# A change to a kernel

A Trainium2 kernel in Tile for eight cores. Each change is traced through the code before it is run; then its result is given, and at the end why.

## The inputs

From the reference program:

~~~python
kernel_name = 'mk_vit_tower_d1_tok_img1024_r4_361add'
~~~

The reference program's inputs, by name, type and shape, before any split over the cores:

~~~text
x: bfloat16 [16, 1, 1024, 256]
L0_tok_W1: bfloat16 [256, 128]
L0_tok_b1: bfloat16 [128]
L0_tok_W2: bfloat16 [128, 1]
L0_tok_b2: bfloat16 [1]
L0_attn_W_k: bfloat16 [256, 256]
L0_attn_W_v: bfloat16 [256, 256]
L0_attn_W_q: bfloat16 [256, 256]
L0_ffn_W1: bfloat16 [8, 1024, 256]
L0_ffn_b1: bfloat16 [8, 1024]
L0_ffn_W2: bfloat16 [8, 256, 1024]
L0_ffn_b2: bfloat16 [8, 256]
~~~

## The kernel

This version passes the check below.

~~~python
import concourse.bass as bass
import concourse.tile as tile
from concourse import mybir
from concourse.libnrt import PhysicalAddress, get_dma_mask_from_physical, logical_to_physical_core_id
from concourse.masks import make_identity
F32 = mybir.dt.float32
BF = mybir.dt.bfloat16
AF = mybir.ActivationFunctionType
OP = mybir.AluOpType
ET = mybir.EngineType
T = 16
D = 256
NH = 16
HW = 1024
def input_shard_spec():
    c = ("core_a", "core_b", "hbm")
    return {
        "x": (None, None, c, None),
        "L0_ffn_W1": (c, None, None),
        "L0_ffn_b1": (c, None),
        "L0_ffn_W2": (c, None, None),
        "L0_ffn_b2": (c, None),
    }
def kernel(tc, ins, outs):
    nc = tc.nc
    x = ins["x"]
    out = outs[0]
    PE, ACT, DVE, POOL = nc.tensor, nc.scalar, nc.vector, nc.gpsimd
    BATCHES = [(0, 3), (3, 6), (6, 9), (9, 11), (11, 12), (12, 13), (13, 14), (14, 15), (15, 16)]
    GROUPS = [(0, 2), (2, 4), (4, 6), (6, 8), (8, 10), (10, 12), (12, 14), (14, 15), (15, 16)]
    from contextlib import ExitStack
    with ExitStack() as es:
        es.enter_context(nc.allow_low_precision(reason="bf16 state and activations"))
        cp = es.enter_context(tc.sbuf_pool(name="const", bufs=1))
        sp = es.enter_context(tc.sbuf_pool(name="state", bufs=2))
        wp = es.enter_context(tc.sbuf_pool(name="work", bufs=2))
        xs = cp.tile([128, T, D], BF, name="xs")
        xv = x[:, 0, :, :].rearrange("t b d -> b t d")
        wn = cp.tile([128, 3, 2, D], BF, name="wn")
        w1 = cp.tile([128, 8, D], BF, name="w1")
        w2 = cp.tile([128, 2, 1024], BF, name="w2")
        b1 = cp.tile([128, 8], BF, name="b1")
        b2 = cp.tile([1, D], BF, name="b2")
        def ldx(eng, i):
            eng.dma_start(out=xs[:, 4 * i:4 * i + 4, :], in_=xv[:, 4 * i:4 * i + 4, :])
        def ldw(eng, i):
            nm = ("L0_attn_W_k", "L0_attn_W_q", "L0_attn_W_v")[i]
            eng.dma_start(out=wn[:, i], in_=ins[nm][:, :].rearrange("(c p) d -> p c d", p=128))
        ident = cp.tile([128, 128], BF, name="ident")
        nident = cp.tile([128, 128], BF, name="nident")
        eps = cp.tile([128, 1], F32, name="eps")
        sel = cp.tile([128, 128], BF, name="sel")
        mhalf = cp.tile([128, 4], F32, name="mhalf")
        scr = cp.tile([128, 1], F32, name="scr")
        wT = cp.tile([128, 2, 3 * D], BF, name="wT")
        xnT = cp.tile([128, 2, T * 128], BF, name="xnT")
        cdiag = cp.tile([128, 128], BF, name="cdiag")
        coff = cp.tile([128, 128], BF, name="coff")
        dg = cp.tile([128, T, 128], BF, name="dg")
        sd = cp.tile([128, T], F32, name="sd")
        wr = cp.tile([128, 2, 3 * D], BF, name="wr")
        qs = cp.tile([128, T, D], BF, name="qs")
        kn = cp.tile([128, T, D], BF, name="kn")
        mg = cp.tile([128, 3 * D], BF, name="mg")
        mall = cp.tile([128, 8, 3 * D], BF, name="mall")
        ybuf = cp.tile([128, T, D], BF, name="ybuf")
        xT = ybuf[:].rearrange("p t d -> p (t d)").rearrange("p (k b) -> p k b", k=2)
        recv = cp.tile([128, 7, T, D], BF, name="recv")
        hbuf = cp.tile([128, T, D], BF, name="hbuf")
        st = cp.tile([128, T, 6], F32, name="st")
        mv = cp.tile([128, T, 2], F32, name="mv")
        rs = cp.tile([128, T], F32, name="rs")
        ks = cp.tile([128, T, 32], F32, name="ks")
        st2 = cp.tile([128, T, 6], F32, name="st2")
        mv2 = cp.tile([128, T, 2], F32, name="mv2")
        ve2 = cp.tile([128, T], F32, name="ve2")
        rs2 = cp.tile([128, T], F32, name="rs2")
        nb2 = cp.tile([128, T], F32, name="nb2")
        w2T = cp.tile([128, 8, D], BF, name="w2T")
        kb = cp.tile([128, T, D], BF, name="kb")
        kr = cp.tile([128, T, 32], BF, name="kr")
        clo = cp.tile([1, D], BF, name="clo")
        groups = [list(range(8))]
        es.enter_context(tc.manual_schedule(engines={ET.PE, ET.Activation, ET.DVE, ET.Pool}))
        for i in range(2):
            nc.sync.dma_start(out=xs[:, 2 * i:2 * i + 2, :], in_=xv[:, 2 * i:2 * i + 2, :])
        ldw(nc.scalar, 0)
        ldx(nc.scalar, 1)
        ldw(nc.sync, 2)
        ldw(nc.sync, 1)
        ldx(nc.sync, 2)
        ldx(nc.sync, 3)
        nc.sync.dma_start(out=w2[:], in_=ins["L0_ffn_W2"][0].rearrange("(c p) o -> p c o", p=128))
        nc.sync.dma_start(out=w1[:], in_=ins["L0_ffn_W1"][0].rearrange("(c p) d -> p c d", p=128))
        nc.sync.dma_start(out=b1[:], in_=ins["L0_ffn_b1"][0].rearrange("(c p) -> p c", p=128))
        nc.sync.dma_start(out=b2[:], in_=ins["L0_ffn_b2"][:, :])
        DVE.memset(eps[:], 1e-5)
        ACT.activation(scr[:], eps[:], AF.Sqrt)
        make_identity(nc, ident[:])
        DVE.tensor_scalar(nident[:], ident[:], -1.0, None, OP.mult)
        POOL.memset(coff[:], -1.0 / D)
        DVE.tensor_tensor(cdiag[:], ident[:], coff[:], OP.add)
        POOL.memset(sel[:], 0.0)
        POOL.memset(sel[0:2, :], 1.0)
        POOL.memset(mhalf[:], -0.5)
        POOL.memset(mg[:, 2 * D:], 0.0)
        def recipk(b):
            kf = ks[:, 4 * b:4 * b + 4, :].rearrange("p t n -> p (t n)")
            DVE.scalar_tensor_tensor(ks[:, 4 * b:4 * b + 4, :], sd[:, 4 * b:4 * b + 4].unsqueeze(2).broadcast_to([128, 4, 32]), 1e-6, ks[:, 4 * b:4 * b + 4, :], OP.mult, OP.add)
            DVE.reciprocal(kr[:, 4 * b:4 * b + 4, :].rearrange("p t n -> p (t n)"), kf)
        def knmul(b):
            DVE.tensor_tensor(
                kn[:, 4 * b:4 * b + 4, :].rearrange("p t (c j n) -> p (t c) j n", c=2, j=8),
                kb[:, 4 * b:4 * b + 4, :].rearrange("p t (c j n) -> p (t c) j n", c=2, j=8),
                kr[:, 4 * b:4 * b + 4, :].rearrange("p t (c n) -> p (t c) n", c=2).unsqueeze(2).broadcast_to([128, 8, 8, NH]),
                OP.mult)
        def diag(t, eng):
            if eng is POOL:
                POOL.tensor_tensor(dg[:, t, :], ident[:], rs[:, t:t + 1].broadcast_to([128, 128]), OP.mult)
            else:
                DVE.tensor_scalar(dg[:, t, :], ident[:], rs[:, t:t + 1], None, OP.mult)
        def strans(u, pt):
            for i in range(2):
                t = 2 * u + i
                for kc in range(2):
                    PE.matmul(pt[:, i, kc, :], xs[:, t, kc * 128:(kc + 1) * 128], dg[:, t, :], start=(i == 0 and kc == 0), stop=True, skip_group_check=True)
        def scopy(u, pt, eng):
            o_ = xnT[:, :, 2 * u * 128:(2 * u + 2) * 128].rearrange("p k (i b) -> p i k b", i=2)
            (ACT.copy if eng is ACT else DVE.tensor_copy)(o_, pt)
        p1 = es.enter_context(tc.psum_pool(name="p1", bufs=1))
        def bank(name):
            return p1.tile([128, 512], F32, name=name)
        rot = {"a": 0, "b": 0}
        ROT = {"a": ("A0", "A1", "z"), "b": ("sqp", "qp", "pt", "dps0")}
        def rbank(r):
            rot[r] += 1
            return bank(ROT[r][(rot[r] - 1) % len(ROT[r])])
        def bfv(t):
            return t[:].bitcast(BF)
        if True:
            POOLSQ = (0, 1, 3, 5)
            ACTSQ = (2, 4, 6, 7)
            pks = {}
            sqs = {}
            wps = {}
            def wtr(m):
                wps[m] = bfv(rbank("a"))[:, 0:512].rearrange("p (a c b) -> p a c b", a=2, c=2)
                for kc in range(2):
                    for c in range(2):
                        PE.transpose(wps[m][:, kc, c, :], wn[:, m, c, kc * 128:(kc + 1) * 128], ident[:])
            def wcp(m, kc, eng):
                o_ = wr[:, kc, m * D:(m + 1) * D].rearrange("p (c j n) -> p c j n", c=2, j=8)
                i_ = wps[m][:, kc].rearrange("p c (n j) -> p c j n", j=8)
                (ACT.copy if eng is ACT else DVE.tensor_copy)(o_, i_)
            def wcen(m):
                p = rbank("b")[:].rearrange("p (a c) -> p a c", a=2)
                for kc in range(2):
                    for k2 in range(2):
                        PE.matmul(p[:, kc, :], (cdiag if k2 == kc else coff)[:], wr[:, k2, m * D:(m + 1) * D], start=k2 == 0, stop=k2 == 1)
                wps[m] = p
            def wfin(m):
                ACT.copy(wT[:, :, m * D:(m + 1) * D], wps[m])
            def m_trans0(nm, u):
                p = bfv(bank(nm)).rearrange("p (u c h i) -> p u c h i", u=2, c=2, h=2)
                for v in range(2):
                    for c in range(2):
                        for hc in range(2):
                            PE.transpose(p[:, v, c, hc, :], w2[:, hc, (2 * (u + v) + c) * 128:(2 * (u + v) + c + 1) * 128], ident[:])
                wps[10 + u] = p
            def m_tcopy(u):
                v = u % 2
                ACT.copy(w2T[:, 2 * u:2 * u + 2, :].rearrange("p c (h o) -> p c h o", h=2), wps[10 + u - v][:, v])
            def stats(u):
                for t in (2 * u, 2 * u + 1):
                    DVE.bn_stats(st[:, t, :], xs[:, t, :])
            def aggr(u):
                for t in (2 * u, 2 * u + 1):
                    DVE.bn_aggr(mv[:, t, :], st[:, t, :])
            def stdv(b):
                ACT.activation(sd[:, 4 * b:4 * b + 4], mv[:, 4 * b:4 * b + 4, 1], AF.Sqrt, bias=eps[:, 0:1])
            pts0 = {}
            def xtr(u):
                pts0[u] = bfv(rbank("a"))[:, 0:512].rearrange("p (a c b) -> p a c b", a=2, c=2)
                for i in range(2):
                    for kc in range(2):
                        PE.transpose(pts0[u][:, i, kc, :], xs[:, 2 * u + i, kc * 128:(kc + 1) * 128], ident[:])
            def xcp(u, eng):
                o_ = xT[:, :, 2 * u * 128:(2 * u + 2) * 128].rearrange("p k (i b) -> p i k b", i=2)
                (ACT.copy if eng is ACT else DVE.tensor_copy)(o_, pts0[u])
            def kproj(u):
                pk = rbank("b")[:].rearrange("p (a c) -> p a c", a=2)
                for i in range(2):
                    t = 2 * u + i
                    for kc in range(2):
                        PE.matmul(pk[:, i, :], xT[:, kc, t * 128:(t + 1) * 128], wT[:, kc, 0:D], start=kc == 0, stop=kc == 1)
                pks[u] = pk
            def kcopy(u):
                ACT.copy(kb[:, 2 * u:2 * u + 2, :], pks[u])
                sqs[u] = hbuf[:, 2 * u:2 * u + 2, :]
                kv = kb[:, 2 * u:2 * u + 2, :]
                if u in ACTSQ:
                    ACT.activation(sqs[u], pks[u], AF.Square)
                else:
                    if u in POOLSQ:
                        POOL.tensor_tensor(sqs[u], kv, kv, OP.mult)
            def dsq(u):
                kv = kb[:, 2 * u:2 * u + 2, :]
                DVE.tensor_tensor(sqs[u], kv, kv, OP.mult)
            kps = {}
            def kred(b):
                kp = rbank("a")[:, 0:128]
                for i in range(2):
                    sv = sqs[2 * b + i].rearrange("p t (c j n) -> p j t c n", c=2, j=8)
                    for j in range(8):
                        PE.matmul(kp[:, i * 64:(i + 1) * 64].rearrange("p (t c n) -> p t c n", t=2, c=2), ident[:], sv[:, j], start=j == 0 and i == 0, stop=j == 7, skip_group_check=True)
                kps[b] = kp
            def ksqrt(b):
                ACT.activation(ks[:, 4 * b:4 * b + 4, :].rearrange("p t n -> p (t n)"), kps[b], AF.Sqrt)
            warm = bank("dps1")
            def fill2(n):
                w = bank("A0")
                for i in range(n):
                    PE.matmul(w[:, 0:128], ident[:], nident[:], start=True, stop=True, skip_group_check=True)
            def fill(n):
                for i in range(n):
                    PE.matmul(warm[:, 0:128], ident[:], nident[:], start=True, stop=True, skip_group_check=True)
            fill(14)
            xtr(0)
            stats(0)
            xcp(0, DVE)
            wtr(0)
            wcp(0, 0, ACT)
            wcp(0, 1, DVE)
            xtr(1)
            fill(2)
            xcp(1, DVE)
            wcen(0)
            wfin(0)
            aggr(0)
            xtr(2)
            xcp(2, DVE)
            wtr(2)
            wcp(2, 0, ACT)
            wcp(2, 1, ACT)
            kproj(0)
            kcopy(0)
            stats(1)
            for u in range(1, 8):
                if u + 2 < 8:
                    xtr(u + 2)
                    xcp(u + 2, DVE)
                if u == 2:
                    wtr(1)
                    aggr(1)
                if u == 3:
                    wcen(2)
                    wcp(1, 0, ACT)
                    wcp(1, 1, ACT)
                    stdv(0)
                kproj(u)
                kcopy(u)
                if u == 3:
                    wfin(2)
                if u == 5:
                    wcen(1)
                    wfin(1)
                    kred(0)
                    aggr(2)
                    aggr(3)
                    DVE.reciprocal(rs[:, 0:4], sd[:, 0:4])
                    diag(0, DVE)
                    diag(1, DVE)
                if u <= 4:
                    stats(u + 1)
                if u == 6:
                    stdv(1)
                    ksqrt(0)
            strans0 = rbank("b")[:].rearrange("p (i k b) -> p i k b", i=2, k=2)
            strans(0, strans0)
            kred(1)
            recipk(0)
            scopy(0, strans0, DVE)
            ksqrt(1)
            DVE.reciprocal(rs[:, 4:8], sd[:, 4:8])
            aggr(4)
            aggr(5)
            knmul(0)
            kred(2)
            ksqrt(2)
            stdv(2)
            for t in range(2, 8):
                diag(t, POOL)
            kred(3)
            ksqrt(3)
            DVE.reciprocal(rs[:, 8:12], sd[:, 8:12])
            for t in range(8, 12):
                diag(t, POOL)
        S = [None, None]
        Q = {}
        dps = {}
        def bj(ap):
            return ap.rearrange("p (j n) -> p j n", j=8).unsqueeze(2).broadcast_to([128, 8, 8, NH])
        def v4(ap):
            return ap.rearrange("p (j i n) -> p j i n", j=8, i=8)
        def vproj(t):
            for h in range(2):
                d = bank(f"dps{h}")[:, 0:128]
                for kc in range(2):
                    PE.matmul(d, xnT[:, kc, t * 128:(t + 1) * 128], wT[:, kc, 2 * D + h * 128:2 * D + (h + 1) * 128], start=kc == 0, stop=(kc == 1 and t == 0), skip_group_check=True)
                dps[t, h] = d
        qp = {}
        def qproj(u):
            p = bank("qp")[:].rearrange("p (a c) -> p a c", a=2)
            for i in range(2):
                t = 2 * u + i
                for kc in range(2):
                    PE.matmul(p[:, i, :], xnT[:, kc, t * 128:(t + 1) * 128], wT[:, kc, D:2 * D], start=kc == 0, stop=kc == 1)
            qp[u] = p
        def qcopy(u):
            ACT.copy(qs[:, 2 * u:2 * u + 2, :], qp[u])
        sqp = {}
        sls = {}
        def qred(t, h):
            if h == 0:
                sqp[t] = bank("sqp")[:, 0:D]
            for j in range(8):
                PE.matmul(sqp[t][:, h * 128:(h + 1) * 128], ident[:], Q[t, h][:, j * 128:(j + 1) * 128], start=(h == 0 and j == 0), stop=j == 7, skip_group_check=True)
        def silu(t):
            sl = wp.tile([128, D], BF, name="sl")
            sc = wp.tile([128, D], BF, name="sc")
            src = sqp[t].rearrange("p (c i n) -> p c i n", c=2, i=8)
            ACT.activation(sl[:].rearrange("p (c n i) -> p c i n", c=2, i=8), src, AF.Silu)
            ACT.copy(sc[:].rearrange("p (c n i) -> p c i n", c=2, i=8), src)
            sls[t] = (sl, sc)
        os_ = {}
        def post_o(t):
            os_[t] = wp.tile([128, D], BF, name="o")
            DVE.tensor_tensor(os_[t][:], sls[t][0][:], sls[t][1][:], OP.mult)
        def post_h(t):
            DVE.tensor_tensor(hbuf[:, t, :], os_[t][:], xs[:, t, :], OP.add)
        def post_s(t):
            DVE.bn_stats(st2[:, t, :], hbuf[:, t, :])
        def post_a(t):
            DVE.bn_aggr(mv2[:, t, :], st2[:, t, :])
        def group_of(t):
            for (a, b) in GROUPS:
                if a <= t < b:
                    return a, b
        def post_v(t):
            a, b = group_of(t)
            if t == b - 1:
                DVE.tensor_scalar(ve2[:, a:b], mv2[:, a:b, 1], 1e-5, None, OP.add)
                power(a, b)
        def post_n(t):
            a, b = group_of(t)
            if t == a:
                DVE.scalar_tensor_tensor(nb2[:, a:b], mv2[:, a:b, 0], -1.0, rs2[:, a:b], OP.mult, OP.mult)
        def power(a, b):
            POOL.tensor_tensor(rs2[:, a:b], ve2[:, a:b], mhalf[:, 0:b - a], OP.pow)
        def power4():
            POOL.tensor_tensor(rs[:, 12:16], sd[:, 12:16], mhalf[:], OP.pow)
        hns = {}
        pts = {}
        hTs = {}
        zs = {}
        def hnorm(t, eng):
            hn = wp.tile([128, D], BF, name="hn")
            if eng is DVE:
                DVE.tensor_scalar(hn[:], hbuf[:, t, :], mv2[:, t, 0:1], rs2[:, t:t + 1], OP.subtract, OP.mult)
            else:
                ACT.activation(hn[:], hbuf[:, t, :], AF.Identity, bias=nb2[:, t:t + 1], scale=rs2[:, t:t + 1])
            hns[t] = hn
        def htrans(t):
            pt = bfv(bank("pt")).rearrange("p (a k b) -> p a k b", a=4, k=2)
            for kc in range(2):
                PE.transpose(pt[:, 0, kc, :], hns[t][:, kc * 128:(kc + 1) * 128], ident[:])
            pts[t] = pt
        def hcopy(t):
            hT = wp.tile([128, 2, 128], BF, name="hT")
            ACT.copy(hT[:], pts[t][:, 0])
            hTs[t] = hT
        def zmm(t):
            g = t // 2
            z = bank("z")[:, 0:D]
            PE.matmul(z, ident[:], hbuf[:, t, :], start=True, stop=False)
            PE.matmul(z, sel[:], mall[:, g, 2 * D:], start=False, stop=False)
            for kc in range(2):
                PE.matmul(z, hTs[t][:, kc, :], mall[:, g, kc * D:(kc + 1) * D], start=False, stop=kc == 1)
            zs[t] = z
        def ycopy(t):
            ACT.copy(ybuf[:, t, :], zs[t])
        P = {}
        U = {}
        dd = {}
        A = {}
        def mulP(t, h):
            P[h] = wp.tile([128, HW], BF, name=f"P{h}", bufs=1)
            for c in range(2):
                r = slice(c * 512, (c + 1) * 512)
                k = kn[:, t, h * 128 + c * 64:h * 128 + (c + 1) * 64].rearrange("p (j n) -> p j n", j=4).unsqueeze(2).broadcast_to([128, 4, 8, NH])
                DVE.tensor_tensor(P[h][:, r].rearrange("p (j i n) -> p j i n", j=4, i=8), S[h][:, r].rearrange("p (j i n) -> p j i n", j=4, i=8), k, OP.mult)
        def red(t, h):
            for j in range(8):
                PE.matmul(dps[t, h], nident[:], P[h][:, j * 128:(j + 1) * 128], start=False, stop=j == 7, skip_group_check=True)
        def delta(t, h):
            dd[h] = wp.tile([128, 128], BF, name=f"d{h}")
            ACT.copy(dd[h][:], dps[t, h])
        def mulU(t, h):
            U[h] = wp.tile([128, HW], BF, name=f"U{h}")
            DVE.tensor_tensor(
                v4(U[h][:]), dd[h][:].rearrange("p (i n) -> p i n", i=8).unsqueeze(1).broadcast_to([128, 8, 8, NH]),
                bj(kn[:, t, h * 128:(h + 1) * 128]), OP.mult)
        def addS():
            for c in range(2):
                A[0, c] = bank(f"A{c}")
                PE.matmul(A[0, c][:], ident[:], S[0][:, c * 512:(c + 1) * 512], start=True, stop=False)
        def addU():
            for c in range(2):
                PE.matmul(A[0, c][:], ident[:], U[0][:, c * 512:(c + 1) * 512], start=False, stop=True)
        def addV():
            A[1] = wp.tile([128, HW], BF, name="A1")
            DVE.tensor_tensor(A[1][:], S[1][:], U[1][:], OP.add)
        def tanh(t, h):
            Sn = sp.tile([128, HW], BF, name=f"S{h}", bufs=3)
            if t == 0:
                ACT.activation(Sn[:], U[h][:], AF.Tanh)
            elif h == 0:
                for c in range(2):
                    ACT.activation(Sn[:, c * 512:(c + 1) * 512], A[0, c][:], AF.Tanh)
            else:
                for c in range(2):
                    ACT.activation(Sn[:, c * 512:(c + 1) * 512], A[1][:, c * 512:(c + 1) * 512], AF.Tanh)
            S[h] = Ss[t, h] = Sn
        Ss = {}
        def mulQ(t, h, eng):
            Q[t, h] = wp.tile([128, HW], BF, name=f"Q{h}", bufs=3)
            eng.tensor_tensor(v4(Q[t, h][:]), v4(Ss[t, h][:]), bj(qs[:, t, h * 128:(h + 1) * 128]), OP.mult)
        mp = {}
        def m_mm(hc):
            mp[hc] = bank("z")
            for c in range(8):
                PE.matmul(mp[hc][:, 0:D], w1[:, c, hc * 128:(hc + 1) * 128], w2T[:, c, :], start=c == 0, stop=c == 7)
        def m_copy(hc):
            ACT.copy(mg[:, hc * D:(hc + 1) * D], mp[hc][:, 0:D])
        def m_bias():
            mp["b"] = mp[0][0:1, D:]
            for c in range(8):
                PE.matmul(mp["b"], b1[:, c:c + 1], w2T[:, c, :], start=c == 0, stop=False)
            PE.matmul(mp["b"], ident[0:1, 0:1], b2[:], start=False, stop=True)
        def m_bhi():
            ACT.copy(mg[0:1, 2 * D:], mp["b"])
        def m_blo():
            PE.matmul(mp["b"], nident[0:1, 0:1], mg[0:1, 2 * D:], start=False, stop=True, skip_group_check=True)
        def m_blc():
            ACT.copy(clo[:], mp["b"])
            nc.sync.dma_start(out=mg[1:2, 2 * D:], in_=clo[:])
        with tc.collective(replica_groups=groups, shared_outs=[mall[:], recv[:]], sems=1 + len(BATCHES)) as cc:
            def m_send():
                cc.remote_dma_broadcast_einops(mall[:], mg[:], remote_sem=cc.sems[0], repeat="R p f -> S p R f")
                cc.wait_inc(cc.sems[0], 16, acquire=[mall[:]])
            def send(bi):
                t0, t1 = BATCHES[bi]
                sem = cc.sems[1 + bi]
                for arm in tc.SwitchCoreId([ET.Pool, ET.SP], n=256):
                    rank = arm.logical % 8
                    node = arm.node_id_4
                    base = arm.logical - rank
                    phys = [logical_to_physical_core_id(base + r, node) for r in range(8)]
                    if rank != 0:
                        dst = PhysicalAddress.from_phys(phys[0])
                        cc.remote_dma(
                            recv[:, rank - 1, t0:t1, :], ybuf[:, t0:t1, :], remote_sem=sem,
                            pid=dst.pnc, routing_id=dst.rid,
                            dma_engine_mask=get_dma_mask_from_physical(phys[rank], phys[0]))
                    else:
                        inc = sum(bin(get_dma_mask_from_physical(phys[r], phys[0])).count("1") for r in range(1, 8))
                        cc.wait_inc(sem, inc, acquire=[recv[:, :, t0:t1, :]])
                        ov = out[t0:t1].rearrange("t b d -> b t d")
                        nc.sync.dma_start(out=ov[0:128], in_=ybuf[:, t0:t1, :])
                        for t in range(t0, t1):
                            nc.sync.dma_start(out=out[t, 128:].rearrange("(r p) d -> p r d", p=128), in_=recv[:, :, t, :])
            done = [0]
            QDVE = (9,)
            def do_y(u):
                ycopy(u)
                if u == BATCHES[done[0]][1] - 1:
                    send(done[0])
                    done[0] += 1
            def m_all(f, *a):
                return lambda: f(*a)
            pxs = {}
            def early_pe(t):
                pxs[t + 1] = bank("pt")[:].rearrange("p (i k b) -> p i k b", i=2, k=2)
                strans(t + 1, pxs[t + 1])
                if t > 0:
                    qproj(t)
            EARLY_ACT = {
                0: [m_all(m_tcopy, 2), m_all(m_tcopy, 3)],
                1: [m_all(m_tcopy, 0), m_all(m_tcopy, 1)],
                2: [m_all(m_copy, 0), m_all(m_bhi), m_all(m_blo), m_all(m_blc)],
                3: [m_all(m_copy, 1)],
            }
            EARLY_PE = {
                2: [m_all(m_mm, 0), m_all(m_bias)],
                3: [m_all(m_mm, 1)],
            }
            vproj(0)
            qproj(0)
            m_trans0("sqp", 2)
            m_trans0("z", 0)
            fill2(20)
            for t in range(T):
                last = t == T - 1
                hn_t, hc_t, y_t = t - 5, t - 6, t - 6
                if t > 0:
                    mulP(t, 0)
                    red(t, 0)
                if t >= 3:
                    post_a(t - 3)
                if hn_t >= 0:
                    post_n(hn_t)
                if hc_t >= 0:
                    htrans(hc_t)
                if t > 0:
                    mulP(t, 1)
                    red(t, 1)
                    addS()
                if t >= 3:
                    post_v(t - 3)
                if t >= 2:
                    silu(t - 2)
                delta(t, 0)
                if hc_t >= 0:
                    hcopy(hc_t)
                if hn_t >= 0:
                    hnorm(hn_t, ACT)
                delta(t, 1)
                if t == 0:
                    qcopy(0)
                    ACT.activation(scr[:], eps[:], AF.Silu)
                if y_t >= 1:
                    do_y(y_t - 1)
                if t >= 2:
                    post_o(t - 2)
                mulU(t, 0)
                if t >= 2:
                    post_h(t - 2)
                mulU(t, 1)
                if t <= 6:
                    early_pe(t)
                if t == 7:
                    qproj(7)
                if t > 0:
                    addU()
                for f in EARLY_PE.get(t, ()):
                    f()
                if t > 0:
                    addV()
                if t - 1 in QDVE:
                    mulQ(t - 1, 1, DVE)
                if t >= 2:
                    post_s(t - 2)
                if t == 0:
                    stats(6)
                if t == 2:
                    stats(7)
                    aggr(6)
                    aggr(7)
                    DVE.tensor_scalar(sd[:, 12:16], mv[:, 12:16, 1], 1e-5, None, OP.add)
                if t == 5:
                    DVE.tensor_tensor(sd[:, 12:16], sd[:, 12:16], rs[:, 12:16], OP.mult)
                if t in (1, 3, 5):
                    recipk((t + 1) // 2)
                if t in (2, 4, 6):
                    knmul(t // 2)
                tanh(t, 0)
                tanh(t, 1)
                if t <= 6:
                    scopy(t + 1, pxs[t + 1], ACT)
                if 1 <= t <= 7:
                    qcopy(t)
                for f in EARLY_ACT.get(t, ()):
                    f()
                if t == 4:
                    m_send()
                    power4()
                    for t_ in range(12, 16):
                        diag(t_, POOL)
                mulQ(t, 0, DVE if last else POOL)
                if t not in QDVE:
                    mulQ(t, 1, DVE if last else POOL)
                if hc_t >= 0:
                    zmm(hc_t)
                if t + 1 < T:
                    vproj(t + 1)
                if t >= 1:
                    qred(t - 1, 0)
                    qred(t - 1, 1)
            htrans(10)
            post_a(13)
            post_v(13)
            hnorm(11, DVE)
            silu(14)
            do_y(9)
            hcopy(10)
            zmm(10)
            htrans(11)
            post_o(14)
            post_h(14)
            qred(15, 0)
            qred(15, 1)
            post_s(14)
            do_y(10)
            hcopy(11)
            zmm(11)
            post_a(14)
            silu(15)
            post_v(14)
            hnorm(12, DVE)
            htrans(12)
            post_o(15)
            post_h(15)
            hnorm(13, DVE)
            post_s(15)
            hcopy(12)
            do_y(11)
            post_a(15)
            zmm(12)
            post_v(15)
            htrans(13)
            hnorm(14, DVE)
            hcopy(13)
            do_y(12)
            zmm(13)
            htrans(14)
            hnorm(15, DVE)
            hcopy(14)
            do_y(13)
            zmm(14)
            htrans(15)
            hcopy(15)
            do_y(14)
            zmm(15)
            do_y(15)
~~~

## The check

Each version is built for the chip and then run in the instruction-level simulator with its race detector on. The run must end, and the outputs must be finite and agree with the reference within bounds. A version can fail by a data race, a semaphore race, a deadlock, NaN or inf, wrong values, a read of memory that it has not written, or a refusal by the build. The simulator fills memory that was never written with NaN and refuses most reads of bytes that still belong to an earlier tile. Tile gives a tile its slot at its first write; tiles of one tag take their slots in the order in which the code first writes them, while other ready work may be reordered; a deadlock over slots is found when the kernel is built. The race detector takes semaphore waits and drains, with what follows from them, as order. Queue order serves between TensorE's matmuls and transposes, except in the row-tile case below; on another engine it does not order a compute instruction's write after an earlier compute instruction's read, whatever the distance. It also counts as data races, when nothing orders them, two engines on one PSUM bank and 32-partition quadrant, reads included; two matmuls from different row tiles of one tiling mode into one bank and quadrant; and two Pool instructions in which different Q7 cores both read or both write the same 16 partitions, the cores being counted from each operand's start partition. A wait on an engine's compute instruction covers its earlier compute instructions. Most reads of SBUF or PSUM bytes last written under another tensor's name are refused, padding included.

## Change 1, to the kernel above

~~~diff
--- before.py
+++ after.py
@@ -139,7 +139,7 @@
             return t[:].bitcast(BF)
         if True:
             POOLSQ = (0, 1, 3, 5)
-            ACTSQ = (2, 4, 6, 7)
+            ACTSQ = (2, 4)
             pks = {}
             sqs = {}
             wps = {}
@@ -167,9 +167,9 @@
                         for hc in range(2):
                             PE.transpose(p[:, v, c, hc, :], w2[:, hc, (2 * (u + v) + c) * 128:(2 * (u + v) + c + 1) * 128], ident[:])
                 wps[10 + u] = p
-            def m_tcopy(u):
+            def m_tcopy(u, eng=None):
                 v = u % 2
-                ACT.copy(w2T[:, 2 * u:2 * u + 2, :].rearrange("p c (h o) -> p c h o", h=2), wps[10 + u - v][:, v])
+                (DVE.tensor_copy if eng is DVE else ACT.copy)(w2T[:, 2 * u:2 * u + 2, :].rearrange("p c (h o) -> p c h o", h=2), wps[10 + u - v][:, v])
             def stats(u):
                 for t in (2 * u, 2 * u + 1):
                     DVE.bn_stats(st[:, t, :], xs[:, t, :])
@@ -261,39 +261,36 @@
                 kcopy(u)
                 if u == 3:
                     wfin(2)
+                if u == 4:
+                    kred(0)
+                    wcen(1)
                 if u == 5:
-                    wcen(1)
+                    ksqrt(0)
                     wfin(1)
-                    kred(0)
                     aggr(2)
                     aggr(3)
                     DVE.reciprocal(rs[:, 0:4], sd[:, 0:4])
                     diag(0, DVE)
                     diag(1, DVE)
+                    recipk(0)
                 if u <= 4:
                     stats(u + 1)
                 if u == 6:
-                    stdv(1)
-                    ksqrt(0)
+                    kred(1)
+                    dsq(6)
+            dsq(7)
+            ksqrt(1)
+            stdv(1)
             strans0 = rbank("b")[:].rearrange("p (i k b) -> p i k b", i=2, k=2)
             strans(0, strans0)
-            kred(1)
-            recipk(0)
             scopy(0, strans0, DVE)
-            ksqrt(1)
-            DVE.reciprocal(rs[:, 4:8], sd[:, 4:8])
-            aggr(4)
-            aggr(5)
             knmul(0)
             kred(2)
             ksqrt(2)
-            stdv(2)
-            for t in range(2, 8):
-                diag(t, POOL)
             kred(3)
             ksqrt(3)
-            DVE.reciprocal(rs[:, 8:12], sd[:, 8:12])
-            for t in range(8, 12):
+            DVE.reciprocal(rs[:, 4:8], sd[:, 4:8])
+            for t in range(2, 8):
                 diag(t, POOL)
         S = [None, None]
         Q = {}
@@ -357,8 +354,8 @@
                 DVE.scalar_tensor_tensor(nb2[:, a:b], mv2[:, a:b, 0], -1.0, rs2[:, a:b], OP.mult, OP.mult)
         def power(a, b):
             POOL.tensor_tensor(rs2[:, a:b], ve2[:, a:b], mhalf[:, 0:b - a], OP.pow)
-        def power4():
-            POOL.tensor_tensor(rs[:, 12:16], sd[:, 12:16], mhalf[:], OP.pow)
+        def power4(b):
+            POOL.tensor_tensor(rs[:, 4 * b:4 * b + 4], sd[:, 4 * b:4 * b + 4], mhalf[:], OP.pow)
         hns = {}
         pts = {}
         hTs = {}
@@ -443,16 +440,14 @@
         def m_copy(hc):
             ACT.copy(mg[:, hc * D:(hc + 1) * D], mp[hc][:, 0:D])
         def m_bias():
-            mp["b"] = mp[0][0:1, D:]
+            mp["b"] = bank("z")[0:1, 0:D]
             for c in range(8):
                 PE.matmul(mp["b"], b1[:, c:c + 1], w2T[:, c, :], start=c == 0, stop=False)
             PE.matmul(mp["b"], ident[0:1, 0:1], b2[:], start=False, stop=True)
         def m_bhi():
             ACT.copy(mg[0:1, 2 * D:], mp["b"])
         def m_blo():
-            PE.matmul(mp["b"], nident[0:1, 0:1], mg[0:1, 2 * D:], start=False, stop=True, skip_group_check=True)
-        def m_blc():
-            ACT.copy(clo[:], mp["b"])
+            DVE.tensor_tensor(clo[:], mp["b"], mg[0:1, 2 * D:], OP.subtract)
             nc.sync.dma_start(out=mg[1:2, 2 * D:], in_=clo[:])
         with tc.collective(replica_groups=groups, shared_outs=[mall[:], recv[:]], sems=1 + len(BATCHES)) as cc:
             def m_send():
@@ -489,20 +484,16 @@
             def m_all(f, *a):
                 return lambda: f(*a)
             pxs = {}
-            def early_pe(t):
-                pxs[t + 1] = bank("pt")[:].rearrange("p (i k b) -> p i k b", i=2, k=2)
-                strans(t + 1, pxs[t + 1])
-                if t > 0:
-                    qproj(t)
             EARLY_ACT = {
-                0: [m_all(m_tcopy, 2), m_all(m_tcopy, 3)],
-                1: [m_all(m_tcopy, 0), m_all(m_tcopy, 1)],
-                2: [m_all(m_copy, 0), m_all(m_bhi), m_all(m_blo), m_all(m_blc)],
+                1: [m_all(m_tcopy, 2), m_all(m_tcopy, 3)],
+                2: [m_all(m_copy, 0)],
                 3: [m_all(m_copy, 1)],
+                4: [m_all(m_bhi)],
             }
             EARLY_PE = {
-                2: [m_all(m_mm, 0), m_all(m_bias)],
-                3: [m_all(m_mm, 1)],
+                1: [m_all(m_mm, 0)],
+                2: [m_all(m_mm, 1)],
+                3: [m_all(m_bias)],
             }
             vproj(0)
             qproj(0)
@@ -519,7 +510,7 @@
                     post_a(t - 3)
                 if hn_t >= 0:
                     post_n(hn_t)
-                if hc_t >= 0:
+                if hc_t >= 1:
                     htrans(hc_t)
                 if t > 0:
                     mulP(t, 1)
@@ -530,11 +521,19 @@
                 if t >= 2:
                     silu(t - 2)
                 delta(t, 0)
-                if hc_t >= 0:
+                if hc_t >= 1:
                     hcopy(hc_t)
                 if hn_t >= 0:
                     hnorm(hn_t, ACT)
+                if 1 <= t <= 6:
+                    scopy(t, pxs[t], ACT)
+                if t == 6:
+                    scopy(7, pxs[7], ACT)
                 delta(t, 1)
+                if 2 <= t <= 8:
+                    qcopy(t - 1)
+                for f in EARLY_ACT.get(t, ()):
+                    f()
                 if t == 0:
                     qcopy(0)
                     ACT.activation(scr[:], eps[:], AF.Silu)
@@ -546,56 +545,74 @@
                 if t >= 2:
                     post_h(t - 2)
                 mulU(t, 1)
-                if t <= 6:
-                    early_pe(t)
-                if t == 7:
-                    qproj(7)
                 if t > 0:
                     addU()
-                for f in EARLY_PE.get(t, ()):
-                    f()
-                if t > 0:
                     addV()
                 if t - 1 in QDVE:
                     mulQ(t - 1, 1, DVE)
                 if t >= 2:
                     post_s(t - 2)
                 if t == 0:
+                    m_tcopy(0, DVE)
+                    m_tcopy(1, DVE)
+                    for u in (4, 5):
+                        aggr(u)
+                    DVE.tensor_scalar(sd[:, 8:12], mv[:, 8:12, 1], 1e-5, None, OP.add)
+                    power4(2)
+                    for t_ in range(8, 12):
+                        diag(t_, POOL)
+                if t == 1:
+                    recipk(1)
+                if t == 2:
                     stats(6)
-                if t == 2:
+                if t == 3:
+                    knmul(1)
+                if t == 4:
+                    m_blo()
                     stats(7)
-                    aggr(6)
-                    aggr(7)
+                    for u in (6, 7):
+                        aggr(u)
                     DVE.tensor_scalar(sd[:, 12:16], mv[:, 12:16, 1], 1e-5, None, OP.add)
+                    DVE.tensor_tensor(sd[:, 8:12], sd[:, 8:12], rs[:, 8:12], OP.mult)
+                    power4(3)
+                    for t_ in range(12, 16):
+                        diag(t_, POOL)
                 if t == 5:
+                    recipk(2)
+                if t == 6:
                     DVE.tensor_tensor(sd[:, 12:16], sd[:, 12:16], rs[:, 12:16], OP.mult)
-                if t in (1, 3, 5):
-                    recipk((t + 1) // 2)
-                if t in (2, 4, 6):
-                    knmul(t // 2)
+                    knmul(2)
+                if t == 8:
+                    recipk(3)
+                if t == 9:
+                    knmul(3)
                 tanh(t, 0)
                 tanh(t, 1)
-                if t <= 6:
-                    scopy(t + 1, pxs[t + 1], ACT)
-                if 1 <= t <= 7:
-                    qcopy(t)
-                for f in EARLY_ACT.get(t, ()):
-                    f()
                 if t == 4:
                     m_send()
-                    power4()
-                    for t_ in range(12, 16):
-                        diag(t_, POOL)
                 mulQ(t, 0, DVE if last else POOL)
                 if t not in QDVE:
                     mulQ(t, 1, DVE if last else POOL)
+                if hc_t == 0:
+                    htrans(0)
+                    hcopy(0)
                 if hc_t >= 0:
                     zmm(hc_t)
+                if t <= 5:
+                    pxs[t + 1] = bank("pt")[:].rearrange("p (i k b) -> p i k b", i=2, k=2)
+                    strans(t + 1, pxs[t + 1])
+                if t == 5:
+                    pxs[7] = bank("z")[:].rearrange("p (i k b) -> p i k b", i=2, k=2)
+                    strans(7, pxs[7])
                 if t + 1 < T:
                     vproj(t + 1)
+                if 1 <= t <= 7:
+                    qproj(t)
                 if t >= 1:
                     qred(t - 1, 0)
                     qred(t - 1, 1)
+                for f in EARLY_PE.get(t, ()):
+                    f()
             htrans(10)
             post_a(13)
             post_v(13)
~~~

### Trace

1. The diff, in order.
   - `ACTSQ` drops 6 and 7.
   - `m_tcopy` gains an engine argument (`w2T`, PSUM banks z and sqp).
   - In the front loop, `kred(0)` and `wcen(1)` move to u=4. `ksqrt(0)` and `recipk(0)` move to u=5, and `kred(1)` to u=6, where `dsq(6)` is new. `dsq(7)`, `ksqrt(1)` and `stdv(1)` follow the loop.
   - `aggr(4)`, `aggr(5)`, `stdv(2)`, the reciprocal of `sd[:, 8:12]` and diags 8 to 11 leave the front.
   - `power4` takes a block number.
   - `m_bias` gets its own z tile. `m_blo` becomes a VectorE subtract with the DMA, and `m_blc` goes.
   - `early_pe` is dissolved; the EARLY tables shift.
   - In the main loop, `htrans(0)`/`hcopy(0)`, `scopy`, `qcopy`, `strans`, `qproj`, the statistics, `recipk` and `knmul` move. `pxs[7]` uses bank z.

2. Squares. For u=6 and 7, `kcopy` sets `sqs[u] = hbuf[...]` and then matches neither list, so nothing is written there. Who fills tokens 12 to 15 of `hbuf` before `kred(3)`? `dsq(6)` follows `kcopy(6)`, and `dsq(7)` follows the loop. Both read `kb`, written by `ACT.copy(kb...)`, and both precede `kred(3)`. `kred(1)` at u=6 needs `sqs[2]` (ScalarE) and `sqs[3]` (Pool), and both exist by then. Closed.

3. Rotation "a" has one slot per bank, so each new first write waits for the old tile's readers; it is safe if it follows them in the code.
   - The order is xtr0 A0, wtr0 A1, xtr1 z, xtr2 A0, wtr2 A1, xtr3 z, xtr4 A0, wtr1 A1, xtr5 z, xtr6 A0, kred0 A1, xtr7 z, kred1 A0, kred2 A1, kred3 z.
   - kred0 replaces wtr1, which both `wcp(1, ...)` calls read at u=3.
   - kred1 replaces xtr6, read by `xcp(6)` at u=4.
   - kred2 replaces kred0, read by `ksqrt(0)` at u=5.
   - kred3 replaces xtr7, read by `xcp(7)` at u=5.
   - Next, `fill2` takes A0 after `ksqrt(1)`, and `m_trans0("z", 0)` takes z after `ksqrt(3)`. Every wait points backward.

4. Rotation "b" runs wcen0 sqp, kproj0 qp, kproj1 pt, kproj2 dps0, wcen2 sqp, kproj3 qp, kproj4 pt, wcen1 dps0, kproj5 sqp, kproj6 qp, kproj7 pt, strans0 dps0.
   - Could `wcen(1)` at u=4 meet an unread tile? dps0 held kproj2, which `kcopy(2)` read at u=2.
   - kproj5 replaces wcen2, read by `wfin(2)` at u=3. strans0 replaces wcen1, read by `wfin(1)` at u=5.
   - `vproj(0)` then takes dps0 after `scopy(0, strans0, DVE)`. No cycle appears.

5. Statistics, front.
   - `recipk(0)` at u=5 reads `sd[:, 0:4]` from `stdv(0)` at u=3 and `ks` from `ksqrt(0)`, just above it.
   - `stdv(1)` reads `mv` 4 to 7; `aggr(2)` and `aggr(3)` stand at u=5, after stats(2) and stats(3).
   - `DVE.reciprocal(rs[:, 4:8], ...)` follows `stdv(1)`, and diags 2 to 7 follow it. Closed.

6. Statistics, blocks 2 and 3.
   - Block 2: at t=0, `aggr(4)` and `aggr(5)` read stats from u=3 and u=4. `sd[:, 8:12]` becomes variance + 1e-5, `power4(2)` gives its -0.5 power in `rs`, and diags 8 to 11 read that.
   - At t=4 `sd` times `rs` gives the square root, and `recipk(2)` at t=5 uses it. Would the meaning of `sd` differ from `stdv`? (v+eps)·(v+eps)^-0.5 is the same standard deviation.
   - Block 3: stats(6) at t=2, then stats(7), aggr and `power4(3)` at t=4, the product at t=6 and `recipk(3)` at t=8.
   - `knmul(1)` at t=3 serves tokens 4 to 7, first read at t=4. `knmul(2)` at t=6 serves token 8, and `knmul(3)` at t=9 serves token 12. All are early enough.

7. Projections.
   - The end of t=0 issues strans(1) into pt. At t=1 `scopy(1)` fills tokens 2 and 3, then `vproj(2)` and `qproj(1)` read them.
   - At t=2 `qcopy(1)` precedes `mulQ(2, ...)`, and `mulQ(1, ...)` uses `qcopy(0)`. In general token t+1 needs `scopy((t+1)//2)`, already issued by iteration t.
   - At t=7, `qproj(7)` uses `scopy(7)` from t=6. At t=8, `qcopy(7)` fills tokens 14 and 15.
   - In qp, `qproj(t)` follows `qcopy(t-1)` in the same iteration.
   - `dg` for strans(4), issued at t=3, comes from t=0; for strans(6) and strans(7), issued at t=5, it comes from t=4.

8. Bank pt at the hand-over. pxs[6] is written at the end of t=5 and read by `scopy(6)` at t=6. Only then does `if hc_t == 0:` run `htrans(0)`. `htrans(1)` comes at t=7, after `hcopy(0)`. `hns[0]` was made at t=5; its two-slot tag reuses that slot for token 2 at t=7, after htrans(0). Closed.

9. Bank z over its life.
   - m_trans0 is read at t=0 by the VectorE `m_tcopy(0)` and `m_tcopy(1)`.
   - m_mm(0) ends t=1 and is read by `m_copy(0)` at t=2. m_mm(1) ends t=2 and is read at t=3. m_bias ends t=3 and is read at t=4 by `m_bhi` and `m_blo`.
   - pxs[7] ends t=5 and is read by `scopy(7)` at t=6. zmm(0) follows it.
   - Bank sqp: `m_tcopy(2)` and `m_tcopy(3)` at t=1 precede `qred(0, 0)`. All four `w2T` parts precede m_mm(0), at the end of t=1.
   - Each reader precedes the next tile.

10. Accumulation bits in z. `m_bias` writes only partition 0. Do its bits disturb strans(7)? The first strans matmul has `start=True` over 128 partitions. The Trainium skill's page on PSUM says such a matmul clears the bits of the whole 2 KiB bank in the quadrants it writes. The three later column blocks therefore overwrite. Closed.

11. The new `m_blo`: `DVE.tensor_tensor(clo[:], mp["b"], mg[0:1, 2 * D:], OP.subtract)`.
   - The shapes are all [1, 256], and only one input is PSUM. The PSUM page allows VectorE one tensor input from there, and the output is SBUF bf16.
   - The sign equals the old `nident` product: bias minus its rounded part.
   - Could it collide with `m_bhi`, a ScalarE read of the same bank and quadrant? It also reads `mg[0:1, 2 * D:]`, which `m_bhi` writes, so it waits for that instruction to complete.
   - The DMA into `mg[1:2, ...]` is issued in the same function, before `m_send` at t=4. `sel` sums rows 0 and 1 as before.

12. The other shared accesses.
   - `m_tcopy` on VectorE reads bf16 from PSUM and writes SBUF, which is legal.
   - `dsq` has two SBUF inputs starting at one partition, so the different-quadrant hang does not apply.
   - `hbuf` squares are consumed by `kred(3)` before `post_h` first writes at t=2.
   - `power4` and its diags use all 128 partitions with equal start partitions, so each Q7 core keeps its own rows.
   - Collective semaphores and counts are unchanged; `do_y(0)` still runs at t=7, after zmm(0) at t=6.

13. The riskiest accesses are bank z carrying pxs[7] between the bias and zmm(0), and the paired ScalarE and VectorE reads of the bias. The first closes by `scopy(7, pxs[7], ACT)` at t=6, ahead of `zmm(hc_t)`. The second closes by the `mg` dependence. No fault was found, so the forecast is a pass. The remaining doubt lies in timing interactions that the printed lines do not decide.

Verdict before the run: it passes the check (chance of passing: 90 in 100).

### Result

The version passed the check.

## Why change 1 passed

A near version deadlocked:

~~~text
concourse.bass_interp.DeadlockException: Deadlock detected!
Tile pt_1062 (needed by I-1063, InstMatmult from kernel.py::373) is waiting for a slot of tag 'pt' (without tag= or offset=, a tile's tag is its name) of pool 'p1' (bufs=1); all of that tag's slots are held by pt_1017.
If the tiles on a line above must be live at the same time, raise bufs= for their tag or give some of them another tag.
Core 0, ins I-1064, InstMatmult from kernel.py::373 deadlocked waiting for instruction I-1063, InstMatmult from kernel.py::373 to start in instruction I-1064
[cut]
~~~

From that version to this one:

~~~diff
--- before.py
+++ after.py
@@ -511,5 +511,5 @@
                 if hn_t >= 0:
                     post_n(hn_t)
-                if hc_t >= 0:
+                if hc_t >= 1:
                     htrans(hc_t)
                 if t > 0:
@@ -522,10 +522,12 @@
                     silu(t - 2)
                 delta(t, 0)
-                if hc_t >= 0:
+                if hc_t >= 1:
                     hcopy(hc_t)
                 if hn_t >= 0:
                     hnorm(hn_t, ACT)
-                if 1 <= t <= 7:
+                if 1 <= t <= 6:
                     scopy(t, pxs[t], ACT)
+                if t == 6:
+                    scopy(7, pxs[7], ACT)
                 delta(t, 1)
                 if 2 <= t <= 8:
@@ -592,9 +594,15 @@
                 if t not in QDVE:
                     mulQ(t, 1, DVE if last else POOL)
+                if hc_t == 0:
+                    htrans(0)
+                    hcopy(0)
                 if hc_t >= 0:
                     zmm(hc_t)
-                if t <= 6:
+                if t <= 5:
                     pxs[t + 1] = bank("pt")[:].rearrange("p (i k b) -> p i k b", i=2, k=2)
                     strans(t + 1, pxs[t + 1])
+                if t == 5:
+                    pxs[7] = bank("z")[:].rearrange("p (i k b) -> p i k b", i=2, k=2)
+                    strans(7, pxs[7])
                 if t + 1 < T:
                     vproj(t + 1)
~~~

The easiest place to break is PSUM bank `pt`, one slot shared by `strans` and `htrans`. `pxs[6]` is filled at the end of t=5, and only `scopy(6)` at t=6 frees it.

In the near version `hc_t >= 0` put `htrans(0)` near the top of t=6, and `hcopy(0)` ahead of `scopy(t, pxs[t], ACT)`. Then `htrans(0)` waits for the slot, `scopy(6)` stands behind `hcopy(0)` on ScalarE, and `hcopy(0)` waits for `htrans(0)`: a cycle. The message fits. It places I-1063 and I-1064 at line 373, which by the hunk numbers of change 1 is the `PE.transpose` in `htrans`; `pt_1062`, needed by I-1063, waits while `pt_1017` holds the only slot. By the code's order these are the tiles of `htrans(0)` and `pxs[6]`.

This version keeps `htrans(0)` and `hcopy(0)` out of the top with `hc_t >= 1`, and issues them under `if hc_t == 0:` after `mulQ`, hence after `scopy(6)`. The near version also wrote `pxs[7]` into `pt` at the end of t=6, where `htrans(1)` at t=7 would have met the same order (not run). Bank `z` takes it at t=5 instead, and `scopy(7, pxs[7], ACT)` at t=6 reads it before `zmm(0)` needs `z`.

The deciding rule, from the message and the code's engine order: with `bufs=1`, the old tile's last reader must not stand behind something that needs the new tile.

On a chip. No chip run of this version is shown, and a pass in the simulator leaves that open.

The trace in hindsight. The forecast was right. Step 8 decided it: `scopy(6)` comes before `htrans(0)`, so `pt` is free at the hand-over. Step 9 closed the companion place, `pxs[7]` in `z` between the bias and `zmm(0)`.

Step 7 is false in one detail: "`qproj(t)` follows `qcopy(t-1)` in the same iteration". That holds for t=2 to 7; at t=1 `qcopy(0)` was issued at t=0. The order is still backward and nothing depends on it.

The slot orders of steps 3 and 4 recount correctly. The pass settles step 13's doubt about timing for the simulator only.

To carry over. When a one-slot PSUM tag passes from one phase's tiles to another's, check at the hand-over iteration that the old tile's evacuating copy is issued before the new tile's first write and is not queued behind a copy that reads the new tile.
